# A change to a kernel

A Trainium2 kernel in raw Bass. Each change is traced through the code before it is run; then its result is given, and at the end why.

## The inputs

The reference program's inputs, by name, type and shape:

~~~text
x: float32 [4, 256, 256]
itok_B_1_2: int32 [4]
itok_B_17_1546: int32 [4]
_lenS: int32 [4]
L0_cond_W_down: float32 [3, 256, 128]
L0_cond_b_down: float32 [3, 128]
L0_cond_W_up: float32 [3, 128, 256]
L0_cond_b_up: float32 [3, 256]
L0_cond_gamma: float32 [3, 256]
L0_cond_beta: float32 [3, 256]
L1_cond_Wq: float32 [256, 256]
L1_cond_Wk: float32 [256, 256]
L1_cond_Wv: float32 [256, 256]
L1_cond_Wp: float32 [256, 256]
L1_cond_bp: float32 [256]
L1_cond_cW1: float32 [256, 1024]
L1_cond_cb1: float32 [1024]
L1_cond_cW2: float32 [1024, 256]
L1_cond_cb2: float32 [256]
L1_cond_mW1: float32 [512, 1024]
L1_cond_mb1: float32 [1024]
L1_cond_mW2: float32 [1024, 256]
L1_cond_mb2: float32 [256]
L2_cond_W_down: float32 [3, 256, 128]
L2_cond_b_down: float32 [3, 128]
L2_cond_W_up: float32 [3, 128, 256]
L2_cond_b_up: float32 [3, 256]
L2_cond_ln_w: float32 [3, 256]
L2_cond_ln_b: float32 [3, 256]
L3_cond_W_down: float32 [3, 256, 128]
L3_cond_b_down: float32 [3, 128]
L3_cond_W_up: float32 [3, 128, 256]
L3_cond_b_up: float32 [3, 256]
L3_cond_gamma: float32 [3, 256]
L3_cond_beta: float32 [3, 256]
~~~

## The kernel

This version passes the check below. Parts that the changes do not touch are left out, as marked.

~~~python
from contextlib import ExitStack
import concourse.bass as bass
from concourse import mybir
P = 128
F32 = mybir.dt.float32
F32R = mybir.dt.float32r
I32 = mybir.dt.int32
ALU = mybir.AluOpType
ACT = mybir.ActivationFunctionType
AX_X = mybir.AxisListType.X
B, S, V = 4, 256, 256
KF = V // P
TT = S // P
CB = 2
NC = B // CB
CT = CB * S
HT = 4 * V // P
E = 3
LN_EPS = 1e-5
HI, LO = 0, 1
PASSES = ((HI, HI), (HI, LO), (LO, HI))
PIECE = 512
RAW_SLOTS = 6
ADP_SLOTS = 4
HID_SLOTS = 3
RING = 6
LAYERS = (0, 2, 3)
BD = {0: 0, 2: 5, 3: 10}
GAMMA = {0: 1, 2: 6}
BETA = {0: 3, 2: 8}
EV = 11
CB1, MB1, BP, CB2, MB2 = 0, HT, 2 * HT, 2 * HT + KF, 2 * HT + 2 * KF
SV = 2 * HT + 3 * KF
def splitter(piece):
    kind, i = piece
    if kind == "x" or (kind == "adp" and i[0] == 0) or (kind == "mn" and i < 2):
        return "AV"
    return "P"
def order():
    o = []
    def split(kind, i):
        o.append(("W", (kind, i)))
    for b in range(2):
        split("x", b)
        split("adp", (0, b))
        o.append(("D", (0, b)))
    split("mn", 2)
    split("mn", 3)
    chain = [("D",), ("U",), ("N",), ("MN",), ("T",), ("Y",), ("S", "E", "V"), ("PT",), ("A",)]
    weights = iter(range(20))
    done = {("D", 0), ("D", 1)}
    for step in range(B + len(chain)):
        for k in reversed(range(len(chain))):
            b = step - k
            if not 0 <= b < B:
                continue
            for kind in chain[k]:
                if (kind, b) in done:
                    continue
                if kind == "MN":
                    if b < 2:
                        o.append(("MN", b))
                    continue
                if kind == "D":
                    split("x", b)
                    split("adp", (0, b))
                    if b == 2:
                        split("mn", 0)
                        split("mn", 1)
                o.append((kind, (0, b) if kind in "DUNT" else b))
        if step >= 1:
            for i in range(2 if step < 9 else 1):
                n = next(weights, None)
                if n is not None:
                    split("w", n)
    late = [("W", ("w", n)) for n in weights]
    adapters = [("W", ("adp", (l, b))) for c in range(NC) for b in range(CB * c, CB * c + CB) for l in (2, 3)]
    def tail(bs):
        seq = [("D", 2), ("U", 2), ("N", 2), ("T", 2), ("D", 3), ("U", 3), ("F", 3)]
        out = []
        for step in range(len(seq) + len(bs) - 1):
            for k in reversed(range(len(seq))):
                if 0 <= step - k < len(bs):
                    out.append((seq[k][0], (seq[k][1], bs[step - k])))
        return out
    for c in range(NC):
        fill = late + adapters[:4] if c == 0 else []
        work = tail(range(0, CB)) if c == 1 else []
        mlp = []
        for ht in range(HT):
            mlp.append([("H1", (c, ht))] + ([("CMS", (c, ht - 1))] if ht else []))
        mlp.append([("CMS", (c, HT - 1)), ("CE", c)])
        mlp.append([("H2A", (c, 0)), ("H2A", (c, 1)), ("H2A", (c, 2)), ("H2B", (c, 0))])
        for ht in range(1, HT):
            nxt = [("H2A", (c, ht + 2))] if ht + 2 < HT else []
            mlp.append([("H2B", (c, ht)), ("MOD", (c, ht - 1))] + nxt)
        mlp.append([("MOD", (c, HT - 1))] + [("ME", b) for b in range(CB * c, CB * c + CB)])
        per = -(-len(work) // (len(mlp) - 3)) if work else 0
        for i, group in enumerate(mlp):
            o.extend(group)
            for _ in range(2):
                if fill:
                    o.append(fill.pop(0))
            if i >= 1 and work:
                o.extend(work[:per])
                del work[:per]
            if c == 1 and 9 <= i and adapters[4:]:
                o.append(adapters.pop(4))
        o.extend(fill + work)
        if c == 0:
            adapters = adapters
    o.extend(adapters[4:])
    o.extend(tail(range(CB, B)))
    assert len(set(o)) == len(o)
    return o
def build(nc, roles, codes, xs, weights, adapters, expert_vecs, expert_rows, vecs, out):
    ORDER = order()
    PIECES = [(*i, splitter(i)) for kind, i in ORDER if kind == "W"]
    nth_of, seen = {}, {}
    for kind, i in ORDER:
        seen[kind] = seen.get(kind, 0) + 1
        nth_of[(kind, i)] = seen[kind]
    def nth(kind, i):
        return nth_of[(kind, i)]
    bank_of, before = {}, {}
    last, n = [None] * RING, 0
    for kind, i in ORDER:
        if kind in ("D", "U", "T", "MN", "Y", "V", "S", "PT", "A", "H1", "H2A"):
            bank_of[(kind, i)] = n % RING
            before[(kind, i)] = last[n % RING]
            last[n % RING] = (kind, i)
            n += 1
    def hid(phase, c, ht):
        return (c * 2 + phase) * HT + ht
    slot_of, split_count, prev_in_slot = {}, {}, {}
    users = [None] * RAW_SLOTS
    counts = {"AV": 0, "P": 0}
    for n, (kind, i, who) in enumerate(PIECES):
        slot_of[(kind, i)] = n % RAW_SLOTS
        prev_in_slot[(kind, i)] = users[n % RAW_SLOTS]
        users[n % RAW_SLOTS] = (kind, i)
    who_of = {(k, i): w for k, i, w in PIECES}
    for kind, i in ORDER:
# ... lines 144 to 146 left out
    use_of_slot = {}
    for n, (kind, i, _) in enumerate(PIECES):
        use_of_slot[(kind, i)] = n // RAW_SLOTS + 1
# ... lines 150 to 152 left out
    with ExitStack() as ctx:
        def sb(name, shape, dt=F32):
            return ctx.enter_context(nc.sbuf_tensor(name, shape, dt))
        def sem(name):
            return ctx.enter_context(nc.semaphore(name))
        raw = sb("raw", [P, RAW_SLOTS, PIECE])
# ... lines 159 to 162 left out
        adp = sb("adp", [P, 2, ADP_SLOTS, PIECE], F32R)
        mn = sb("mn", [P, 2, 2, KF, V], F32R)
        xin = sb("xin", [P, 2, 2, KF, S], F32R)
        xmid = sb("xmid", [P, 2, 2, KF, S], F32R)
        res = sb("res", [P, B, KF, S])
        qk = sb("qk", [P, 2, KF, S], F32R)
        vv = sb("vv", [P, 2, 2, TT, V], F32R)
        prob = sb("prob", [P, TT, S])
# ... lines 171 to 173 left out
        hidden_full = sb("hidden_full", [P, 2, CT])
# ... lines 175 to 177 left out
        yn = sb("yn", [P, 2, TT, V])
        full = sb("full", [P, KF, S])
        gb = sb("gb", [P, 2, 2, V])
        rows = sb("rows", [P, 2, 3, V], F32R)
        ones_row = sb("ones_row", [P, B, P], F32R)
        ident_r = sb("ident_r", [P, P], F32R)
        ident = ident_r[:, :].bitcast(F32)
        ev = sb("ev", [P, B, EV])
        sv = sb("sv", [P, SV])
# ... lines 187 to 202 left out
        ring = [ctx.enter_context(nc.psum_tensor(f"ring{i}", [P, 512], F32)) for i in range(RING)]
        acc = ctx.enter_context(nc.psum_tensor("acc", [P, KF, CT], F32))
        def bank(kind, i, two=2):
            return ring[bank_of[(kind, i)]][:, :].rearrange("p (a b) -> p a b", a=two)
        s_raw = [sem(f"raw_landed{i}") for i in range(RAW_SLOTS)]
        s_vec, s_code, s_rows = sem("vecs_landed"), sem("codes_landed"), sem("rows_landed")
        s_ev = sem("expert_vecs_landed")
        s_gb = [sem(f"gamma_beta_landed{i}") for i in range(2)]
        s_out = sem("out_landed")
        act_w, dve_w, pool_hi, pool_w = sem("act_W_hi"), sem("dve_W_lo"), sem("pool_W_hi"), sem("pool_W_lo")
        pool_zero, pool_const = sem("pool_zeros"), sem("pool_constants")
        dve_const, dve_rows, dve_link = sem("dve_constants"), sem("dve_rows"), sem("dve_link")
        pe = {k: sem(f"pe_{k}") for k in ("D", "U", "T", "MN", "Y", "V", "S", "PT", "A", "hidden", "hidden_used")}
        act = {k: sem(f"act_{k}") for k in ("D", "N", "T", "MN", "Y", "V", "E", "PT", "A", "hidden", "CE")}
# ... lines 217 to 220 left out
        def freed(step):
# ... lines 222 to 238 left out
            return [(act["hidden"], 2 * (m + 1))]
        def split_done(piece):
            return (dve_w if who_of[piece] == "AV" else pool_w), split_count[piece]
        def split_target(piece, part):
            kind, i = piece
            if kind == "x":
                return xin[:, part, i % 2, :, :].rearrange("p a b -> p (a b)")
            if kind == "adp":
                return adp[:, part, adp_slot[i], :]
            if kind == "mn":
                return w4[:, part, 2 * i:2 * i + 2, :].rearrange("p a b -> p (a b)")
            if i < 4:
                return w1[:, part, 2 * i:2 * i + 2, :, :].rearrange("p a b c -> p (a b c)")
            if i < 8:
                return w2[:, part, 2 * (i - 4):2 * (i - 4) + 2, :].rearrange("p a b -> p (a b)")
            if i < 16:
                return w3[:, part, i - 8, :, :].rearrange("p a b -> p (a b)")
            return w4[:, part, 2 * (i - 16):2 * (i - 16) + 2, :].rearrange("p a b -> p (a b)")
        def target_free(piece):
            kind, i = piece
            if kind == "x" and i >= 2:
                return [(pe["U"], nth("U", (0, i - 2)))]
            if kind == "adp" and adp_before[i]:
                return [(pe["U"], nth("U", adp_before[i]))]
            if kind == "w" and i >= 16:
                return [(pe["MN"], 2)]
            return []
        def layer_in(l, b, part):
            return (xmid if l == 3 else xin)[:, part, b % 2]
        def attn_of(b, part, kf):
            return attn[:, b // CB, part, kf, (b % CB) * S:(b % CB + 1) * S]
        def pair(kind, i, part):
            return {"MN": mn[:, part, i % 2], "Y": qk[:, part], "V": vv[:, part, i % 2],
                    "PT": probT[:, part]}[kind]
        def layer_out(l, b):
            return res[:, b] if l == 0 else full
        li = {l: n for n, l in enumerate(LAYERS)}
        block = ctx.enter_context(nc.Block())
        @block.sync
        def _(sp):
            role = [sp.value_load(roles[0:1, b:b + 1], min_val=0, max_val=E - 1) for b in range(B)]
            def load(kind, i):
                slot = slot_of[(kind, i)]
                if prev_in_slot[(kind, i)]:
                    sp.wait_ge(*split_done(prev_in_slot[(kind, i)]))
                if kind == "adp":
                    src = adapters[bass.ds(role[i[1]] + E * li[i[0]], 1), :, :].rearrange("o p n -> p (o n)")
                else:
                    src = weights[{"mn": 0, "w": 4}[kind] + i, :, :]
                sp.dma_start(raw[:, slot, :], src).then_inc(s_raw[slot], 16)
            def gamma_beta(b):
                if b >= 2:
                    sp.wait_ge(dve["F"], 2 * nth("F", (3, b - 2)))
                sp.dma_start(gb[:, b % 2, :, :].rearrange("p a v -> p (a v)"),
                             expert_rows[bass.ds(role[b], 1), 3 * V:5 * V].partition_broadcast(P)
                             .rearrange("p o n -> p (o n)")).then_inc(s_gb[b % 2], 16)
            for n, (kind, i, _) in enumerate(PIECES):
                if kind != "x":
                    load(kind, i)
                if n == 1:
                    for b in range(B):
                        sp.dma_start(ev[:, b, :], expert_vecs[bass.ds(role[b], 1), :, :]
                                     .rearrange("o p n -> p (o n)")).then_inc(s_ev, 16)
                    for b in range(B):
                        sp.dma_start(full[b:b + 1, :, :].rearrange("p a b -> p (a b)"),
                                     expert_rows[bass.ds(role[b], 1), 0:2 * V]).then_inc(s_rows, 16)
                        sp.dma_start(yn[b:b + 1, 0, 0, :],
                                     expert_rows[bass.ds(role[b], 1), 2 * V:3 * V]).then_inc(s_rows, 16)
                if n == 20:
                    gamma_beta(0)
                    gamma_beta(1)
            for kind, i in ORDER:
                if kind != "F":
                    continue
                b = i[1]
                for tt in range(TT):
                    sp.wait_ge(dve["F"], TT * (nth("F", i) - 1) + tt + 1)
                    sp.dma_start(out[b, tt * P:(tt + 1) * P, :], res[:, b, tt, :]).then_inc(s_out, 16)
                if b < 2:
                    gamma_beta(b + 2)
            sp.wait_ge(s_out, 16 * B * TT)
        @block.gpsimd
        def _(pool):
            link = [0]
            def step(ins):
                link[0] += 1
                ins.then_inc(pool_eps, 1)
                pool.wait_ge(pool_eps, link[0])
            eye = yn[:, 1, 0, 0:P]
            pool.memset(eye, 0.0).then_inc(pool_zero, 1)
            pool.memset(prob[:, :, :], 1.0).then_inc(pool_zero, 1)
            pool.memset(mhalf[:, :], -0.5).then_inc(pool_const, 1)
            pool.iota(feat_i[:, :], pattern=[[P, KF]], base=0, channel_multiplier=1).then_inc(pool_const, 1)
            pool.wait_ge(pool_zero, 2)
            pool.affine_select(out=eye, in_=eye, compare_op=ALU.not_equal, fill=1.0, base=0,
                               pattern=[[-1, P]], channel_multiplier=1).then_inc(pool_const, 1)
            for b in range(B):
                pool.affine_select(out=prob[:, b // 2, (b % 2) * P:(b % 2 + 1) * P],
                                   in_=prob[:, b // 2, (b % 2) * P:(b % 2 + 1) * P],
                                   compare_op=ALU.is_equal, fill=0.0, base=-b,
                                   pattern=[[0, P]], channel_multiplier=1).then_inc(pool_const, 1)
            for kind, i in ORDER:
                if kind == "W" and who_of[i] == "P":
                    slot = slot_of[i]
                    pool.wait_ge(s_raw[slot], 16 * use_of_slot[i])
                    for s, v in target_free(i):
                        pool.wait_ge(s, v)
                    pool.tensor_scalar(split_target(i, HI), raw[:, slot, :], 1.0, 0.0, ALU.mult, ALU.add)\
                        .then_inc(pool_hi, 1)
                    pool.wait_ge(pool_hi, split_count[i])
                    pool.tensor_tensor(split_target(i, LO), raw[:, slot, :], split_target(i, HI).bitcast(F32),
                                       ALU.subtract).then_inc(pool_w, 1)
                if kind == "U":
                    n = li[i[0]]
                    pool.wait_ge(dve["U"], nth("U", i))
                    pool.tensor_tensor(rstd[:, n, i[1], :], veps[:, n, i[1], :], mhalf[:, :], ALU.pow)\
                        .then_inc(pool_rstd, 1)
        @block.scalar
        def _(a):
            for b in range(B):
                slot = slot_of[("x", b)]
                if prev_in_slot[("x", b)]:
                    continue
                a.dma_start(raw[:, slot, :], xs[b, :, :]).then_inc(s_raw[slot], 16)
            a.dma_start(code_i[:, :], codes.partition_broadcast(P).rearrange("p o n -> p (o n)")).then_inc(s_code, 16)
            a.dma_start(sv[:, :], vecs).then_inc(s_vec, 16)
            late_x = [b for b in range(B) if prev_in_slot[("x", b)]]
            def gelu_pair(hi, whole, src, bias, done):
                a.activation(hi, src, ACT.Gelu, bias=bias).then_inc(done, 1)
                a.activation(whole, src, ACT.Gelu, bias=bias).then_inc(done, 1)
            for kind, i in ORDER:
                if kind == "W" and who_of[i] == "AV":
                    slot = slot_of[i]
                    a.wait_ge(s_raw[slot], 16 * use_of_slot[i])
                    for s, v in target_free(i):
                        a.wait_ge(s, v)
                    a.activation(split_target(i, HI), raw[:, slot, :], ACT.Copy).then_inc(act_w, 1)
                    for b in late_x:
                        if prev_in_slot[("x", b)] == i:
                            a.wait_ge(*split_done(i))
                            s2 = slot_of[("x", b)]
                            a.dma_start(raw[:, s2, :], xs[b, :, :]).then_inc(s_raw[s2], 16)
                elif kind == "D":
                    l, b = i
                    k = nth("D", i)
                    if k == 1:
                        a.wait_ge(s_ev, 16 * B)
# ... lines 386 to 463 left out
        def _(v):
            link = [0]
            def step(ins):
                link[0] += 1
                ins.then_inc(dve_link, 1)
                v.wait_ge(dve_link, link[0])
            v.wait_ge(pool_const, 3 + B)
            v.tensor_copy(ident_r[:, :], yn[:, 1, 0, 0:P]).then_inc(dve_rows, 1)
            v.tensor_copy(ones_row[:, :, :].rearrange("p b n -> p (b n)"),
                          prob[:, :, :].rearrange("p a b -> p (a b)")).then_inc(dve_const, 1)
            def bias_rows():
                v.memset(rows[:, :, :, :].bitcast(F32), 0.0).then_inc(dve_link, 1)
                link[0] += 1
                v.wait_ge(dve_link, link[0])
                v.wait_ge(s_rows, 32 * B)
                v.tensor_copy(rows[0:B, HI, 0:2, :], full[0:B, :, :]).then_inc(dve_link, 1)
                v.tensor_copy(rows[0:B, HI, 2, :], yn[0:B, 0, 0, :]).then_inc(dve_link, 1)
                link[0] += 2
                v.wait_ge(dve_link, link[0])
                step(v.tensor_tensor(rows[0:B, LO, 0:2, :], full[0:B, :, :], rows[0:B, HI, 0:2, :].bitcast(F32),
                                     ALU.subtract))
                v.tensor_tensor(rows[0:B, LO, 2, :], yn[0:B, 0, 0, :], rows[0:B, HI, 2, :].bitcast(F32),
                                ALU.subtract).then_inc(dve_rows, 1)
            def cms_biases():
                v.wait_ge(s_code, 16)
                v.wait_ge(s_vec, 16)
                step(v.tensor_copy(code_f[:, :], code_i[:, :]))
                step(v.tensor_copy(feat_f[:, :], feat_i[:, :]))
                for kf in range(KF):
                    step(v.tensor_scalar(cbias[:, kf, :], code_f[:, :], feat_f[:, kf:kf + 1],
                                         sv[:, CB2 + kf:CB2 + kf + 1], ALU.is_equal, ALU.add))
                    ins = v.tensor_scalar(rbias[:, kf, :], cbias[:, kf, :], sv[:, MB2 + kf:MB2 + kf + 1], None, ALU.add)
                    if kf == 0:
                        step(ins)
                ins.then_inc(dve_const, 1)
            for kind, i in ORDER:
                if kind == "W" and who_of[i] == "AV":
                    v.wait_ge(act_w, split_count[i])
                    v.tensor_tensor(split_target(i, LO), raw[:, slot_of[i], :], split_target(i, HI).bitcast(F32),
                                    ALU.subtract).then_inc(dve_w, 1)
                elif kind == "D":
                    k = nth("D", i)
                    if k == 1:
                        bias_rows()
                    v.wait_ge(act["D"], 2 * k)
                    v.tensor_tensor(act_h[:, k % 2, LO, :], act_full[:, :], act_h[:, k % 2, HI, :].bitcast(F32),
                                    ALU.subtract).then_inc(dve["D"], 1)
                elif kind == "U":
                    l, b = i
# ... lines 513 to 542 left out
                    v.tensor_copy(xmid[:, HI, b % 2], layer_out(l, b)[:, :, :]).then_inc(dve["T"], 1)
# ... lines 544 to 546 left out
                elif kind in ("MN", "Y", "V", "PT"):
                    v.wait_ge(act[kind], nth(kind, i))
                    v.tensor_tensor(pair(kind, i, LO), bank(kind, i), pair(kind, i, HI).bitcast(F32),
                                    ALU.subtract).then_inc(dve[kind], 1)
                elif kind == "S":
                    v.wait_ge(pe["S"], nth("S", i))
                    step(v.tensor_reduce(smax[:, i, :], bank("S", i), AX_X, ALU.max))
                    v.tensor_scalar(nmax[:, i, :], smax[:, i, :], -V ** -0.5, None, ALU.mult).then_inc(dve["max"], 1)
                elif kind == "E":
                    v.wait_ge(act["E"], TT * nth("E", i))
# ... lines 557 to 560 left out
                    if i == B - 1:
                        cms_biases()
# ... lines 563 to 565 left out
                        v.scalar_tensor_tensor(out=attn_of(i, LO, kf), in0=bank("A", i)[:, kf, :],
                                               scalar=sv[:, BP + kf:BP + kf + 1], in1=attn_of(i, HI, kf).bitcast(F32),
                                               op0=ALU.add, op1=ALU.subtract).then_inc(dve["A"], 1)
# ... lines 569 to 605 left out
                    v.tensor_scalar(res[:, i], res[:, i], 0.0, 1.0, ALU.max, ALU.min).then_inc(dve["ME"], 1)
# ... lines 607 to 609 left out
                elif kind == "F":
# ... lines 611 to 614 left out
                    v.wait_ge(s_gb[b % 2], 16 * (b // 2 + 1))
                    for tt in range(TT):
                        step(v.scalar_tensor_tensor(out=res[:, b, tt, :], in0=bank("U", i)[:, tt, :],
                                                    scalar=mv[:, n, b, tt, 0:1], in1=gb[:, b % 2, 0, :],
                                                    op0=ALU.subtract, op1=ALU.mult))
# ... lines 620 to 623 left out
        def _(t):
            def take(step):
                if before[step]:
                    for s, n in freed(before[step]):
                        t.wait_ge(s, n)
            def products(out, pairs):
                todo = [(lhs(p), rhs(q)) for lhs, rhs in pairs for p, q in PASSES]
                for n, (l, r) in enumerate(todo):
                    ins = t.matmul(out, l, r, start=(n == 0), stop=(n == len(todo) - 1))
                return ins
            for kind, i in ORDER:
# ... lines 635 to 649 left out
                elif kind == "U":
# ... lines 651 to 655 left out
                    for tt in range(TT):
                        o = bank("U", i)[:, tt, :]
                        t.matmul(o, ones_row[:, b, :], rows[:, HI, li[l], :], start=True, stop=False)
                        t.matmul(o, ones_row[:, b, :], rows[:, LO, li[l], :], start=False, stop=False)
# ... lines 660 to 773 left out
def kernel(**inputs):
# ... lines 775 to 779 left out
    def tiles(w):
        return w.reshape(w.shape[0] // P, P, w.shape[1]).transpose(1, 0, 2)
    def columns(*vecs):
        return np.concatenate([u.reshape(-1, P).T for u in vecs], axis=1)
    def cut(w):
        return w.reshape(P, -1, PIECE).transpose(1, 0, 2)
    def hidden_tiles(w):
        k, h = w.shape
        return w.reshape(k // P, P, h // P, P).transpose(1, 2, 0, 3).reshape(P, -1)
    weights = np.concatenate([
        np.stack([tiles(a["L1_cond_" + n].T if n != "Wp" else a["L1_cond_Wp"]).reshape(P, PIECE)
                  for n in ("Wq", "Wk", "Wv", "Wp")]),
        cut(hidden_tiles(a["L1_cond_cW1"])), cut(tiles(a["L1_cond_cW2"]).reshape(P, -1)),
        cut(hidden_tiles(a["L1_cond_mW1"])), cut(tiles(a["L1_cond_mW2"]).reshape(P, -1))])
    adapters = np.stack([
        np.concatenate([tiles(a[f"L{l}_cond_W_down"][e]).reshape(P, -1), a[f"L{l}_cond_W_up"][e]], axis=1)
        for l in LAYERS for e in range(E)])
    expert_vecs = np.stack([columns(
        a["L0_cond_b_down"][e], a["L0_cond_gamma"][e], a["L0_cond_beta"][e],
        a["L2_cond_b_down"][e], a["L2_cond_ln_w"][e], a["L2_cond_ln_b"][e],
        a["L3_cond_b_down"][e]) for e in range(E)])
    expert_rows = np.concatenate([a["L0_cond_b_up"], a["L2_cond_b_up"], a["L3_cond_b_up"],
                                  a["L3_cond_gamma"], a["L3_cond_beta"]], axis=1)
    vecs = columns(*(a["L1_cond_" + n] for n in ("cb1", "mb1", "bp", "cb2", "mb2")))
    xs = a["x"].transpose(0, 2, 1).reshape(B, KF, P, S).transpose(0, 2, 1, 3).reshape(B, P, KF * S)
    arrays = {
        "roles": a["itok_B_1_2"].reshape(1, B), "codes": a["itok_B_17_1546"].reshape(1, B),
        "xs": xs, "weights": weights, "adapters": adapters, "expert_vecs": expert_vecs,
# ... lines 808 to 810 left out
    args = [nc.dram_tensor(k, v.shape, mybir.dt.from_np(v.dtype), kind="ExternalInput").ap()
            for k, v in arrays.items()]
    out = nc.dram_tensor("out_x", out_shape, F32, kind="ExternalOutput").ap()
# ... lines 814 to 817 left out
~~~

## The check

Each version is built for the chip and then run in the instruction-level simulator with its race detector on. The run must end, and the outputs must be finite and agree with the reference within bounds. A version can fail by a data race, a semaphore race, a deadlock, NaN or inf, wrong values, a read of memory that it has not written, or a refusal by the build. The simulator fills memory that was never written with NaN and refuses most reads of bytes that still belong to an earlier tile.

## Change 1, to the kernel above

~~~diff
--- before.py
+++ after.py
@@ -18,6 +18,7 @@
 E = 3
 LN_EPS = 1e-5
 HI, LO = 0, 1
+LO_ROW = 32
 PASSES = ((HI, HI), (HI, LO), (LO, HI))
 PIECE = 512
 RAW_SLOTS = 6
@@ -33,87 +34,88 @@
 SV = 2 * HT + 3 * KF
 def splitter(piece):
     kind, i = piece
-    if kind == "x" or (kind == "adp" and i[0] == 0) or (kind == "mn" and i < 2):
+    if kind == "x" or (kind == "adp" and i[0] == 0) or (kind == "mn" and i >= 2):
         return "AV"
     return "P"
+def diagonals(chain, n):
+    for d in range(len(chain) + n - 1):
+        yield [(kind, d - k) for k in reversed(range(len(chain))) if 0 <= d - k < n for kind in chain[k]]
 def order():
     o = []
     def split(kind, i):
         o.append(("W", (kind, i)))
-    for b in range(2):
-        split("x", b)
-        split("adp", (0, b))
-        o.append(("D", (0, b)))
-    split("mn", 2)
-    split("mn", 3)
-    chain = [("D",), ("U",), ("N",), ("MN",), ("T",), ("Y",), ("S", "E", "V"), ("PT",), ("A",)]
+    split("mn", 0)
+    split("mn", 1)
+    split("x", 0)
+    split("adp", (0, 0))
+    split("x", 1)
+    o.append(("D", (0, 0)))
+    split("adp", (0, 1))
+    o.append(("ROWS", 0))
+    split("x", 2)
+    o.append(("D", (0, 1)))
     weights = iter(range(20))
-    done = {("D", 0), ("D", 1)}
-    for step in range(B + len(chain)):
-        for k in reversed(range(len(chain))):
-            b = step - k
-            if not 0 <= b < B:
-                continue
-            for kind in chain[k]:
-                if (kind, b) in done:
-                    continue
-                if kind == "MN":
-                    if b < 2:
-                        o.append(("MN", b))
-                    continue
-                if kind == "D":
-                    split("x", b)
-                    split("adp", (0, b))
-                    if b == 2:
-                        split("mn", 0)
-                        split("mn", 1)
-                o.append((kind, (0, b) if kind in "DUNT" else b))
-        if step >= 1:
-            for i in range(2 if step < 9 else 1):
-                n = next(weights, None)
-                if n is not None:
-                    split("w", n)
-    late = [("W", ("w", n)) for n in weights]
-    adapters = [("W", ("adp", (l, b))) for c in range(NC) for b in range(CB * c, CB * c + CB) for l in (2, 3)]
-    def tail(bs):
-        seq = [("D", 2), ("U", 2), ("N", 2), ("T", 2), ("D", 3), ("U", 3), ("F", 3)]
-        out = []
-        for step in range(len(seq) + len(bs) - 1):
-            for k in reversed(range(len(seq))):
-                if 0 <= step - k < len(bs):
-                    out.append((seq[k][0], (seq[k][1], bs[step - k])))
-        return out
+    for d, steps in enumerate(diagonals([("U",), ("N",), ("T",), ("Y",), ("S", "E", "V"), ("PT",), ("A",)], B)):
+        for kind, b in steps:
+            o.append((kind, (0, b) if kind in "UNT" else b))
+        if d == 0:
+            split("adp", (0, 2))
+            o.append(("D", (0, 2)))
+            split("x", 3)
+            split("mn", 2)
+            split("mn", 3)
+        if d == 1:
+            split("adp", (0, 3))
+            o.append(("D", (0, 3)))
+            o.append(("MN", 0))
+        if d == 2:
+            o.append(("MN", 1))
+        for _ in range(1 if d < 4 else 2):
+            split("w", next(weights))
+    o.append(("CB", 0))
+    later = [("W", ("w", n)) for n in weights] + [("W", ("adp", (l, b))) for b in range(CB) for l in (2, 3)]
+    last = [("W", ("adp", (l, b))) for b in range(CB, B) for l in (2, 3)]
+    def adapters(bs):
+        chain = [[("D", 2)], [("U", 2)], [("N", 2)], [("T", 2)], [("D", 3)], [("U", 3)], [("F", 3)]]
+        return [(kind, (l, bs[j])) for steps in diagonals(chain, len(bs)) for (kind, l), j in steps]
+    mlp = []
     for c in range(NC):
-        fill = late + adapters[:4] if c == 0 else []
-        work = tail(range(0, CB)) if c == 1 else []
-        mlp = []
+        ends = [("MOD", (c - 1, HT - 2)), ("MOD", (c - 1, HT - 1))] if c else []
         for ht in range(HT):
-            mlp.append([("H1", (c, ht))] + ([("CMS", (c, ht - 1))] if ht else []))
-        mlp.append([("CMS", (c, HT - 1)), ("CE", c)])
-        mlp.append([("H2A", (c, 0)), ("H2A", (c, 1)), ("H2A", (c, 2)), ("H2B", (c, 0))])
-        for ht in range(1, HT):
-            nxt = [("H2A", (c, ht + 2))] if ht + 2 < HT else []
-            mlp.append([("H2B", (c, ht)), ("MOD", (c, ht - 1))] + nxt)
-        mlp.append([("MOD", (c, HT - 1))] + [("ME", b) for b in range(CB * c, CB * c + CB)])
-        per = -(-len(work) // (len(mlp) - 3)) if work else 0
-        for i, group in enumerate(mlp):
-            o.extend(group)
-            for _ in range(2):
-                if fill:
-                    o.append(fill.pop(0))
-            if i >= 1 and work:
-                o.extend(work[:per])
-                del work[:per]
-            if c == 1 and 9 <= i and adapters[4:]:
-                o.append(adapters.pop(4))
-        o.extend(fill + work)
-        if c == 0:
-            adapters = adapters
-    o.extend(adapters[4:])
-    o.extend(tail(range(CB, B)))
+            use = [("CMS", (c, ht - 2))] if ht >= 2 else ends[ht:ht + 1]
+            mlp.append([("H1", (c, ht))] + use)
+            if c and ht == 1:
+                mlp[-1] += [("ME", b) for b in range(CB * (c - 1), CB * c)]
+        mlp.append([("H2A", (c, 0)), ("CMS", (c, HT - 2))])
+        mlp.append([("H2A", (c, 1)), ("CMS", (c, HT - 1)), ("CE", c)])
+        mlp.append([("H2A", (c, 2)), ("H2A", (c, 3))])
+        for ht in range(HT):
+            mlp.append([("H2B", (c, ht))])
+            if ht >= 2:
+                mlp[-1].append(("MOD", (c, ht - 2)))
+            if 1 <= ht and ht + 3 < HT:
+                mlp[-1].append(("H2A", (c, ht + 3)))
+    mlp.append([("MOD", (NC - 1, HT - 2))])
+    mlp.append([("MOD", (NC - 1, HT - 1))] + [("ME", b) for b in range(CB * (NC - 1), B)])
+    work = adapters(range(CB))
+    first = len(mlp) // 2 + 1
+    for n, group in enumerate(mlp):
+        o.extend(group)
+        if n > first and work:
+            left = len(mlp) - n
+            k = -(-len(work) // left)
+            o.extend(work[:k])
+            del work[:k]
+        for _ in range(2):
+            if later:
+                o.append(later.pop(0))
+        if n > first + 6 and last:
+            o.append(last.pop(0))
+    o.extend(later + work + last)
+    o.extend(adapters(range(CB, B)))
     assert len(set(o)) == len(o)
     return o
-def build(nc, roles, codes, xs, weights, adapters, expert_vecs, expert_rows, vecs, out):
+def build(nc, roles, codes, xs, weights, adapters0, adapters, expert_rows, vecs, out):
     ORDER = order()
     PIECES = [(*i, splitter(i)) for kind, i in ORDER if kind == "W"]
     nth_of, seen = {}, {}
@@ -122,31 +124,41 @@
         nth_of[(kind, i)] = seen[kind]
     def nth(kind, i):
         return nth_of[(kind, i)]
+    needed_until = {"U": ("N", "F"), "S": ("E",), "H2A": ("H2B",)}
+    where = {step: n for n, step in enumerate(ORDER)}
     bank_of, before = {}, {}
-    last, n = [None] * RING, 0
-    for kind, i in ORDER:
+    last, free_at = [None] * RING, [n - RING for n in range(RING)]
+    for n, (kind, i) in enumerate(ORDER):
         if kind in ("D", "U", "T", "MN", "Y", "V", "S", "PT", "A", "H1", "H2A"):
-            bank_of[(kind, i)] = n % RING
-            before[(kind, i)] = last[n % RING]
-            last[n % RING] = (kind, i)
-            n += 1
+            k = min(range(RING), key=lambda m: free_at[m])
+            bank_of[(kind, i)], before[(kind, i)] = k, last[k]
+            last[k] = (kind, i)
+            free_at[k] = next(where[(q, i)] for q in needed_until.get(kind, (kind,)) if (q, i) in where)
+            assert free_at[k] >= n
     def hid(phase, c, ht):
         return (c * 2 + phase) * HT + ht
-    slot_of, split_count, prev_in_slot = {}, {}, {}
-    users = [None] * RAW_SLOTS
+    place_of, place_before, landing = {}, {}, {}
+    users, n = {}, 0
+    for kind, i, who in PIECES:
+        if kind == "x":
+            place = ("res", i)
+        elif kind == "mn" and i >= 2:
+            place = ("gb", i - 2)
+        else:
+            place = ("raw", n % RAW_SLOTS)
+            n += 1
+        place_of[(kind, i)] = place
+        before_it = users.setdefault(place, [])
+        place_before[(kind, i)] = before_it[-1] if before_it else None
+        before_it.append((kind, i))
+        landing[(kind, i)] = 16 * len(before_it)
     counts = {"AV": 0, "P": 0}
-    for n, (kind, i, who) in enumerate(PIECES):
-        slot_of[(kind, i)] = n % RAW_SLOTS
-        prev_in_slot[(kind, i)] = users[n % RAW_SLOTS]
-        users[n % RAW_SLOTS] = (kind, i)
+    split_count = {}
     who_of = {(k, i): w for k, i, w in PIECES}
     for kind, i in ORDER:
         if kind == "W":
             counts[who_of[i]] += 1
             split_count[i] = counts[who_of[i]]
-    use_of_slot = {}
-    for n, (kind, i, _) in enumerate(PIECES):
-        use_of_slot[(kind, i)] = n // RAW_SLOTS + 1
     adp_pieces = [i for k, i, _ in PIECES if k == "adp"]
     adp_slot = {i: n % ADP_SLOTS for n, i in enumerate(adp_pieces)}
     adp_before = {i: (adp_pieces[n - ADP_SLOTS] if n >= ADP_SLOTS else None) for n, i in enumerate(adp_pieces)}
@@ -155,7 +167,7 @@
             return ctx.enter_context(nc.sbuf_tensor(name, shape, dt))
         def sem(name):
             return ctx.enter_context(nc.semaphore(name))
-        raw = sb("raw", [P, RAW_SLOTS, PIECE])
+        raw = sb("raw", [P, RAW_SLOTS, PIECE + EV])
         w1 = sb("w1", [P, 2, HT, KF, P], F32R)
         w2 = sb("w2", [P, 2, HT, V], F32R)
         w3 = sb("w3", [P, 2, HT, 2 * KF, P], F32R)
@@ -178,7 +190,7 @@
         yn = sb("yn", [P, 2, TT, V])
         full = sb("full", [P, KF, S])
         gb = sb("gb", [P, 2, 2, V])
-        rows = sb("rows", [P, 2, 3, V], F32R)
+        rows = sb("rows", [P, 3, V], F32R)
         ones_row = sb("ones_row", [P, B, P], F32R)
         ident_r = sb("ident_r", [P, P], F32R)
         ident = ident_r[:, :].bitcast(F32)
@@ -206,7 +218,7 @@
             return ring[bank_of[(kind, i)]][:, :].rearrange("p (a b) -> p a b", a=two)
         s_raw = [sem(f"raw_landed{i}") for i in range(RAW_SLOTS)]
         s_vec, s_code, s_rows = sem("vecs_landed"), sem("codes_landed"), sem("rows_landed")
-        s_ev = sem("expert_vecs_landed")
+        s_x = [sem(f"x_landed{b}") for b in range(B)]
         s_gb = [sem(f"gamma_beta_landed{i}") for i in range(2)]
         s_out = sem("out_landed")
         act_w, dve_w, pool_hi, pool_w = sem("act_W_hi"), sem("dve_W_lo"), sem("pool_W_hi"), sem("pool_W_lo")
@@ -239,6 +251,16 @@
             return [(act["hidden"], 2 * (m + 1))]
         def split_done(piece):
             return (dve_w if who_of[piece] == "AV" else pool_w), split_count[piece]
+        def source(piece):
+            where, n = place_of[piece]
+            if where == "res":
+                return res[:, n].rearrange("p a b -> p (a b)")
+            if where == "gb":
+                return gb[:, n].rearrange("p a b -> p (a b)")
+            return raw[:, n, 0:PIECE]
+        def landed(piece):
+            where, n = place_of[piece]
+            return {"res": s_x, "gb": s_gb, "raw": s_raw}[where][n], landing[piece]
         def split_target(piece, part):
             kind, i = piece
             if kind == "x":
@@ -276,35 +298,45 @@
         block = ctx.enter_context(nc.Block())
         @block.sync
         def _(sp):
-            role = [sp.value_load(roles[0:1, b:b + 1], min_val=0, max_val=E - 1) for b in range(B)]
+            role = {}
             def load(kind, i):
-                slot = slot_of[(kind, i)]
-                if prev_in_slot[(kind, i)]:
-                    sp.wait_ge(*split_done(prev_in_slot[(kind, i)]))
+                piece = (kind, i)
+                if place_before[piece]:
+                    sp.wait_ge(*split_done(place_before[piece]))
                 if kind == "adp":
-                    src = adapters[bass.ds(role[i[1]] + E * li[i[0]], 1), :, :].rearrange("o p n -> p (o n)")
+                    l, b = i
+                    if b not in role:
+                        role[b] = sp.value_load(roles[0:1, b:b + 1], min_val=0, max_val=E - 1)
+                    if l == 0:
+                        dst = raw[:, place_of[piece][1], :]
+                        src = adapters0[bass.ds(role[b], 1), :, :].rearrange("o p n -> p (o n)")
+                    else:
+                        dst = source(piece)
+                        src = adapters[bass.ds(role[b] + E * (li[l] - 1), 1), :, :].rearrange("o p n -> p (o n)")
                 else:
+                    dst = source(piece)
                     src = weights[{"mn": 0, "w": 4}[kind] + i, :, :]
-                sp.dma_start(raw[:, slot, :], src).then_inc(s_raw[slot], 16)
+                s, _ = landed(piece)
+                sp.dma_start(dst, src).then_inc(s, 16)
             def gamma_beta(b):
                 if b >= 2:
                     sp.wait_ge(dve["F"], 2 * nth("F", (3, b - 2)))
+                else:
+                    sp.wait_ge(*split_done(("mn", 2 + b)))
                 sp.dma_start(gb[:, b % 2, :, :].rearrange("p a v -> p (a v)"),
                              expert_rows[bass.ds(role[b], 1), 3 * V:5 * V].partition_broadcast(P)
                              .rearrange("p o n -> p (o n)")).then_inc(s_gb[b % 2], 16)
-            for n, (kind, i, _) in enumerate(PIECES):
-                if kind != "x":
-                    load(kind, i)
-                if n == 1:
+            loads = [(kind, i) for kind, i, _ in PIECES if kind != "x"]
+            for piece in sorted(loads, key=lambda q: 0 if q in (("adp", (0, 0)), ("adp", (0, 1))) else 1):
+                if piece[0] == "mn" and piece[1] < 2:
+                    continue
+                load(*piece)
+                if piece == ("adp", (0, 2)):
+                    role[3] = sp.value_load(roles[0:1, 3:4], min_val=0, max_val=E - 1)
                     for b in range(B):
-                        sp.dma_start(ev[:, b, :], expert_vecs[bass.ds(role[b], 1), :, :]
-                                     .rearrange("o p n -> p (o n)")).then_inc(s_ev, 16)
-                    for b in range(B):
-                        sp.dma_start(full[b:b + 1, :, :].rearrange("p a b -> p (a b)"),
-                                     expert_rows[bass.ds(role[b], 1), 0:2 * V]).then_inc(s_rows, 16)
-                        sp.dma_start(yn[b:b + 1, 0, 0, :],
-                                     expert_rows[bass.ds(role[b], 1), 2 * V:3 * V]).then_inc(s_rows, 16)
-                if n == 20:
+                        sp.dma_start(hidden_full[b:b + 1, :, :].rearrange("p a b -> p (a b)")[:, 0:3 * V],
+                                     expert_rows[bass.ds(role[b], 1), 0:3 * V]).then_inc(s_rows, 16)
+                if piece == ("w", 16):
                     gamma_beta(0)
                     gamma_beta(1)
             for kind, i in ORDER:
@@ -326,27 +358,28 @@
                 pool.wait_ge(pool_eps, link[0])
             eye = yn[:, 1, 0, 0:P]
             pool.memset(eye, 0.0).then_inc(pool_zero, 1)
-            pool.memset(prob[:, :, :], 1.0).then_inc(pool_zero, 1)
+            pool.memset(prob[:, :, :], 0.0).then_inc(pool_zero, 1)
             pool.memset(mhalf[:, :], -0.5).then_inc(pool_const, 1)
             pool.iota(feat_i[:, :], pattern=[[P, KF]], base=0, channel_multiplier=1).then_inc(pool_const, 1)
             pool.wait_ge(pool_zero, 2)
             pool.affine_select(out=eye, in_=eye, compare_op=ALU.not_equal, fill=1.0, base=0,
                                pattern=[[-1, P]], channel_multiplier=1).then_inc(pool_const, 1)
             for b in range(B):
-                pool.affine_select(out=prob[:, b // 2, (b % 2) * P:(b % 2 + 1) * P],
-                                   in_=prob[:, b // 2, (b % 2) * P:(b % 2 + 1) * P],
-                                   compare_op=ALU.is_equal, fill=0.0, base=-b,
-                                   pattern=[[0, P]], channel_multiplier=1).then_inc(pool_const, 1)
+                part = prob[:, b // 2, (b % 2) * P:(b % 2 + 1) * P]
+                for n, row in enumerate((b, LO_ROW + b)):
+                    pool.wait_ge(pool_zero, 2 + n * (b + 1))
+                    pool.affine_select(out=part, in_=part, compare_op=ALU.not_equal, fill=1.0, base=-row,
+                                       pattern=[[0, P]], channel_multiplier=1)\
+                        .then_inc(pool_zero if n == 0 else pool_const, 1)
             for kind, i in ORDER:
                 if kind == "W" and who_of[i] == "P":
-                    slot = slot_of[i]
-                    pool.wait_ge(s_raw[slot], 16 * use_of_slot[i])
+                    pool.wait_ge(*landed(i))
                     for s, v in target_free(i):
                         pool.wait_ge(s, v)
-                    pool.tensor_scalar(split_target(i, HI), raw[:, slot, :], 1.0, 0.0, ALU.mult, ALU.add)\
+                    pool.tensor_scalar(split_target(i, HI), source(i), 1.0, 0.0, ALU.mult, ALU.add)\
                         .then_inc(pool_hi, 1)
                     pool.wait_ge(pool_hi, split_count[i])
-                    pool.tensor_tensor(split_target(i, LO), raw[:, slot, :], split_target(i, HI).bitcast(F32),
+                    pool.tensor_tensor(split_target(i, LO), source(i), split_target(i, HI).bitcast(F32),
                                        ALU.subtract).then_inc(pool_w, 1)
                 if kind == "U":
                     n = li[i[0]]
@@ -355,34 +388,29 @@
                         .then_inc(pool_rstd, 1)
         @block.scalar
         def _(a):
-            for b in range(B):
-                slot = slot_of[("x", b)]
-                if prev_in_slot[("x", b)]:
-                    continue
-                a.dma_start(raw[:, slot, :], xs[b, :, :]).then_inc(s_raw[slot], 16)
+            def load_x(b):
+                a.dma_start(res[:, b].rearrange("p a b -> p (a b)"), xs[b, :, :]).then_inc(s_x[b], 16)
+            load_x(0)
+            load_x(1)
+            for i in range(2):
+                s, _ = landed(("mn", i))
+                a.dma_start(source(("mn", i)), weights[i, :, :]).then_inc(s, 16)
+            load_x(2)
+            load_x(3)
+            a.dma_start(sv[:, :], vecs).then_inc(s_vec, 16)
             a.dma_start(code_i[:, :], codes.partition_broadcast(P).rearrange("p o n -> p (o n)")).then_inc(s_code, 16)
-            a.dma_start(sv[:, :], vecs).then_inc(s_vec, 16)
-            late_x = [b for b in range(B) if prev_in_slot[("x", b)]]
             def gelu_pair(hi, whole, src, bias, done):
                 a.activation(hi, src, ACT.Gelu, bias=bias).then_inc(done, 1)
                 a.activation(whole, src, ACT.Gelu, bias=bias).then_inc(done, 1)
             for kind, i in ORDER:
                 if kind == "W" and who_of[i] == "AV":
-                    slot = slot_of[i]
-                    a.wait_ge(s_raw[slot], 16 * use_of_slot[i])
+                    a.wait_ge(*landed(i))
                     for s, v in target_free(i):
                         a.wait_ge(s, v)
-                    a.activation(split_target(i, HI), raw[:, slot, :], ACT.Copy).then_inc(act_w, 1)
-                    for b in late_x:
-                        if prev_in_slot[("x", b)] == i:
-                            a.wait_ge(*split_done(i))
-                            s2 = slot_of[("x", b)]
-                            a.dma_start(raw[:, s2, :], xs[b, :, :]).then_inc(s_raw[s2], 16)
+                    a.activation(split_target(i, HI), source(i), ACT.Copy).then_inc(act_w, 1)
                 elif kind == "D":
                     l, b = i
                     k = nth("D", i)
-                    if k == 1:
-                        a.wait_ge(s_ev, 16 * B)
                     a.wait_ge(pe["D"], k)
                     if k >= 2:
                         a.wait_ge(dve["D"], k - 1)
@@ -472,18 +500,13 @@
             v.tensor_copy(ones_row[:, :, :].rearrange("p b n -> p (b n)"),
                           prob[:, :, :].rearrange("p a b -> p (a b)")).then_inc(dve_const, 1)
             def bias_rows():
-                v.memset(rows[:, :, :, :].bitcast(F32), 0.0).then_inc(dve_link, 1)
-                link[0] += 1
-                v.wait_ge(dve_link, link[0])
-                v.wait_ge(s_rows, 32 * B)
-                v.tensor_copy(rows[0:B, HI, 0:2, :], full[0:B, :, :]).then_inc(dve_link, 1)
-                v.tensor_copy(rows[0:B, HI, 2, :], yn[0:B, 0, 0, :]).then_inc(dve_link, 1)
-                link[0] += 2
-                v.wait_ge(dve_link, link[0])
-                step(v.tensor_tensor(rows[0:B, LO, 0:2, :], full[0:B, :, :], rows[0:B, HI, 0:2, :].bitcast(F32),
-                                     ALU.subtract))
-                v.tensor_tensor(rows[0:B, LO, 2, :], yn[0:B, 0, 0, :], rows[0:B, HI, 2, :].bitcast(F32),
-                                ALU.subtract).then_inc(dve_rows, 1)
+                step(v.memset(rows[:, :, :].bitcast(F32), 0.0))
+                v.wait_ge(s_rows, 16 * B)
+                landed_rows = hidden_full[0:B, :, :].rearrange("p a b -> p (a b)")[:, 0:3 * V]
+                flat = rows[:, :, :].rearrange("p l n -> p (l n)")
+                step(v.tensor_copy(flat[0:B, :], landed_rows))
+                v.tensor_tensor(flat[LO_ROW:LO_ROW + B, :], landed_rows, flat[0:B, :].bitcast(F32), ALU.subtract)\
+                    .then_inc(dve_rows, 1)
             def cms_biases():
                 v.wait_ge(s_code, 16)
                 v.wait_ge(s_vec, 16)
@@ -499,12 +522,12 @@
             for kind, i in ORDER:
                 if kind == "W" and who_of[i] == "AV":
                     v.wait_ge(act_w, split_count[i])
-                    v.tensor_tensor(split_target(i, LO), raw[:, slot_of[i], :], split_target(i, HI).bitcast(F32),
+                    if i[0] == "adp":
+                        step(v.tensor_copy(ev[:, i[1][1], :], raw[:, place_of[i][1], PIECE:PIECE + EV]))
+                    v.tensor_tensor(split_target(i, LO), source(i), split_target(i, HI).bitcast(F32),
                                     ALU.subtract).then_inc(dve_w, 1)
                 elif kind == "D":
                     k = nth("D", i)
-                    if k == 1:
-                        bias_rows()
                     v.wait_ge(act["D"], 2 * k)
                     v.tensor_tensor(act_h[:, k % 2, LO, :], act_full[:, :], act_h[:, k % 2, HI, :].bitcast(F32),
                                     ALU.subtract).then_inc(dve["D"], 1)
@@ -548,6 +571,10 @@
                     v.wait_ge(act[kind], nth(kind, i))
                     v.tensor_tensor(pair(kind, i, LO), bank(kind, i), pair(kind, i, HI).bitcast(F32),
                                     ALU.subtract).then_inc(dve[kind], 1)
+                elif kind == "ROWS":
+                    bias_rows()
+                elif kind == "CB":
+                    cms_biases()
                 elif kind == "S":
                     v.wait_ge(pe["S"], nth("S", i))
                     step(v.tensor_reduce(smax[:, i, :], bank("S", i), AX_X, ALU.max))
@@ -558,8 +585,6 @@
                     for tt in range(TT):
                         v.tensor_scalar(prob[:, tt, :], prob[:, tt, :], rsum[:, i, tt:tt + 1], None, ALU.mult)\
                             .then_inc(dve["E"], 1)
-                    if i == B - 1:
-                        cms_biases()
                 elif kind == "A":
                     v.wait_ge(act["A"], KF * nth("A", i))
                     for kf in range(KF):
@@ -612,7 +637,7 @@
                     n = li[l]
                     k = nth("F", i)
                     v.wait_ge(pool_rstd, nth("U", i))
-                    v.wait_ge(s_gb[b % 2], 16 * (b // 2 + 1))
+                    v.wait_ge(s_gb[b % 2], 16 * (b // 2 + 2))
                     for tt in range(TT):
                         step(v.scalar_tensor_tensor(out=res[:, b, tt, :], in0=bank("U", i)[:, tt, :],
                                                     scalar=mv[:, n, b, tt, 0:1], in1=gb[:, b % 2, 0, :],
@@ -655,8 +680,7 @@
                         t.wait_ge(dve_const, 1)
                     for tt in range(TT):
                         o = bank("U", i)[:, tt, :]
-                        t.matmul(o, ones_row[:, b, :], rows[:, HI, li[l], :], start=True, stop=False)
-                        t.matmul(o, ones_row[:, b, :], rows[:, LO, li[l], :], start=False, stop=False)
+                        t.matmul(o, ones_row[:, b, :], rows[:, li[l], :], start=True, stop=False)
                         for p in (HI, LO):
                             for kf in range(KF):
                                 t.matmul(o[:, kf * P:(kf + 1) * P], layer_in(l, b, p)[:, kf, tt * P:(tt + 1) * P],
@@ -794,17 +818,17 @@
     adapters = np.stack([
         np.concatenate([tiles(a[f"L{l}_cond_W_down"][e]).reshape(P, -1), a[f"L{l}_cond_W_up"][e]], axis=1)
         for l in LAYERS for e in range(E)])
-    expert_vecs = np.stack([columns(
+    adapters0 = np.stack([np.concatenate([adapters[e], columns(
         a["L0_cond_b_down"][e], a["L0_cond_gamma"][e], a["L0_cond_beta"][e],
         a["L2_cond_b_down"][e], a["L2_cond_ln_w"][e], a["L2_cond_ln_b"][e],
-        a["L3_cond_b_down"][e]) for e in range(E)])
+        a["L3_cond_b_down"][e])], axis=1) for e in range(E)])
     expert_rows = np.concatenate([a["L0_cond_b_up"], a["L2_cond_b_up"], a["L3_cond_b_up"],
                                   a["L3_cond_gamma"], a["L3_cond_beta"]], axis=1)
     vecs = columns(*(a["L1_cond_" + n] for n in ("cb1", "mb1", "bp", "cb2", "mb2")))
     xs = a["x"].transpose(0, 2, 1).reshape(B, KF, P, S).transpose(0, 2, 1, 3).reshape(B, P, KF * S)
     arrays = {
         "roles": a["itok_B_1_2"].reshape(1, B), "codes": a["itok_B_17_1546"].reshape(1, B),
-        "xs": xs, "weights": weights, "adapters": adapters, "expert_vecs": expert_vecs,
+        "xs": xs, "weights": weights, "adapters0": adapters0, "adapters": adapters[E:],
         "expert_rows": expert_rows, "vecs": vecs}
     arrays = {f"in_{k}": np.ascontiguousarray(v) for k, v in arrays.items()}
     nc = bacc.Bacc("TRN2", target_bir_lowering=False, num_devices=1, dynamic_dma_scratch_size=1024)
~~~

### Trace

1. The diff, in order.
- `LO_ROW = 32`. `splitter` moves mn 0,1 to Pool and mn 2,3 to ACT/DVE.
- `order()` is rewritten. `ROWS` and `CB` are new steps, x2 comes before D(0,1), and CMS and MOD lag by two.
- Ring banks are chosen by `free_at`. Each piece has a place: res for x, gb for mn 2,3, raw otherwise.
- `raw` rows gain EV columns and `rows` loses its HI/LO axis. `s_ev` goes and `s_x` comes.
- SP loads adapters0, rows land in `hidden_full`, and gamma_beta waits for mn splits.
- Pool writes ones at rows b and 32+b. ACT loads x, mn0 and mn1. DVE copies ev. F waits `b // 2 + 2`. U drops one matmul per tt. The host arrays change to match.

2. Places. The order opens mn0 raw0, mn1 raw1, x0, adp00 raw2, x1, adp01 raw3, x2, adp02 raw4, x3, mn2 gb0, mn3 gb1, w0 raw5, adp03 raw0, w1 raw1. ACT issues mn0 to `s_raw[0]`. SP issues adp03 to the same semaphore only after `split_done(("mn",0))`, pool_w>=1, and Pool had waited for 16. The two DMAs never share the semaphore in flight, which is the danger the Trainium skill's DMA page warns of. `landing` gives 32 for adp03.

3. gb. mn2 brings `s_gb[0]` to 16. gamma_beta(0) waits for its dve_w count, then reaches 32, and gamma_beta(2) reaches 48. F for b=0 waits 16*2=32 and for b=2 waits 48. DVE's low split waits act_w, so ACT's read is also over before gb is overwritten. Counts agree.

4. Does x landing in res collide with the layer output? `layer_out(0,b)` is res[:,b]. Its writer needs U(0,b), which needs D(0,b), which needs the split of x b by both engines. The exact waits of D and N are left out; the data chain gives the order.

5. ev. Who writes it now that `a.wait_ge(s_ev, 16 * B)` is gone? adp(0,b) lands 523 columns. ACT waits for the landing, DVE waits act_w, and `step(v.tensor_copy(ev[:, i[1][1], :], ...PIECE:PIECE + EV))` completes before dve_w rises. The PE D step consumes that adapter and ACT reads the bias after pe["D"]. The missing wait is replaced. adapters0 is 256+256+11 = 523 wide, matching `raw[:, slot, :]`.

6. Roles. adp00 and adp01 load first, then adp02, so roles 0 to 2 exist. `role[3]` is loaded before the row loop. `adapters[E:]` is indexed by role+3*(li-1), maximum 2+3=5 of 6. Host dictionary order equals the `build` argument order.

7. ones_row. Trips: b=0 waits 2, select at row 0 raises pool_zero to 3, and the second waits 3. b=1 waits 2, then 4. b=3's second waits 6. Each second wait needs every earlier pool_zero increment, so it cannot be met early. pool_const ends at 3+4=7, as DVE expects. `not_equal` with base -row puts 1 only at that partition over zeros.

8. Bias rows. The memset zeroes all partitions, rows 0:4 get HI, rows 32:36 get LO. Both inputs of the subtract start in quadrant 0 and only the output in quadrant 1. The Trainium skill's VectorE page ties its hang to two SBUF inputs in different quadrants, so this is clear of it. Each dependent operation is waited through `step`. One K=128 matmul then sums HI+LO. dve_rows still rises twice. `hidden_full` has 1024 columns against 768 used, and its first gelu write comes after U, hence after the rows were read.

9. Can ACT at x2 deadlock? It waits pe["U"]>=1 before its own D(0,1). PE does D(0,0), D(0,1), U(0,0). PE D(0,1) needs x1 and adp01, both split earlier. U(0,0) needs D(0,0)'s activations and DVE's ROWS, both before x2 in those streams. x3 waits for U(0,1); ACT's D(0,1) is behind it, PE has D(0,2) first with x2 and adp02 split, then U(0,1). Banks so far are D00:0, D01:1, U0:2, D02:3, U1:4, so neither step waits for a bank. No cycle.

10. act_h has two halves. D k=3 needs U 1 finished and D k=4 needs U 2. The x2 and x3 waits on ACT already impose exactly those, whatever the omitted ACT lines do.

11. Ring pressure. A bank still live when chosen would hang PE. U lives to N in the next diagonal, with N placed before the next U: one live. H2A 0,1,2,3 are live before H2B0: four. After H2B0 three remain, and from ht=1 on each H2B(ht) precedes H2A(ht+3). In chunk 1, U(2,1) at group 26 lasts to N at 28, and U(3,0) at 31 to F at 33. At most five live with one left for transient steps. Six banks hold it.

12. Hidden slots, three. H1(ht) reuses the slot of ht-3, whose CMS follows H1(ht-1). H2B0 is index 8 and needs 5: CMS5 follows H1(7). H2B3 needs MOD0, after H2B2. H1(1,0) is 16 and needs 13, MOD5 after H2B7. H1(1,1) needs MOD6, placed after H1(1,0). H1(1,2) needs MOD7. All precede.

13. acc: MOD(0,7) and ME 0,1 precede CMS(1,0); CE precedes MOD0. H2A now precedes CE; whether it avoids CE's output is in left-out lines, though the split into H2A and H2B suggests that H2B carries it.

14. Pool and late adapters. mlp has 40 groups, first=21. Work runs one item per group from 22: D20, U20, D21, N20, U21, T20, N21, D30, T21, U30, D31, F30, U31, F31. Pieces (2,2),(3,2),(2,3),(3,3) come at 28 to 31. (3,2) waits for U(3,0), at 31: Pool has already made rstd for U20 and U21, and U30 needs nothing later from Pool. (3,3) follows U30 in Pool's stream and waits for U31 at 34; F30 has its rstd by then. No cycle. w16 to w19 wait pe MN>=2, well before group 0.

15. cms_biases at CB comes after A(3) and before the first CE, and dve_const still reaches 2. A's use of sv preceded cms_biases already for early batches; its wait lies in unseen lines. Space falls: +264 B raw, -3072 B rows.

16. MN's waits on changed owners are not shown. Both halves of each pair are split before MN0 in order, and `split_done` picks the owner's semaphore if it is used there. That is the leftover doubt. The riskiest printed access is the early x2 split into xin[0], closed by `return [(pe["U"], nth("U", (0, i - 2)))]`. No printed line yields a fault, so the forecast is a pass.

Verdict before the run: it passes the check (chance of passing: 77 in 100).

### Result

The version passed the check.

## Why change 1 passed

A near version failed with a data race:

~~~text
RaceCondition: Single-core race (core 0)
READ(gb) without proper synchronization with prior op WRITE(gb) that updates gamma_beta_landed0 to 48, but this READ only waited on gamma_beta_landed0 >= 32. The prior op is SDMA packets on HWDGE queue of SP (qSPDynamicHW) engines 0,1,2,3,4,5,6,7,8,9,10,11,12,13,14,15 (#42 on engine 0).
Prior Instruction I-261 :  SP DMACopy out=[dt.float32@gb_set:[[1024, 128], [1, 512]], R64[SP_bcreg0_lo:SP_bcreg0_hi]] in=[dt.float32@in_expert_rows_set:R[SP_tmp_259][[0, 128], [1, 512]], R64[SP_bcreg0_lo:SP_bcreg0_hi]] queue=qSPDynamicHW mode=Copy oob_is_err=True cce_op=AluOpType.bypass single_packet=False ant_dge_precooked=True  update:S[gamma_beta_landed0]+=16
[cut]
~~~

From that version to this one:

~~~diff
--- before.py
+++ after.py
@@ -638,5 +638,5 @@
                     k = nth("F", i)
                     v.wait_ge(pool_rstd, nth("U", i))
-                    v.wait_ge(s_gb[b % 2], 16 * (b // 2 + 1))
+                    v.wait_ge(s_gb[b % 2], 16 * (b // 2 + 2))
                     for tt in range(TT):
                         step(v.scalar_tensor_tensor(out=res[:, b, tt, :], in0=bank("U", i)[:, tt, :],
~~~

The semaphores `s_gb` now count an extra load. `place = ("gb", i - 2)` sends mn 2 and mn 3 into `gb` first, so each semaphore already stands at 16 before any gamma and beta. For batch 0 the row load brings `s_gb[0]` to 32, and for batch 2 to 48. The line `v.wait_ge(s_gb[b % 2], 16 * (b // 2 + 2))` asks for exactly 32 and 48.

The near version kept `16 * (b // 2 + 1)`. Its message names a READ of `gb` that waited for 32 while the prior WRITE updates `gamma_beta_landed0` to 48. That matches F of batch 2 against gamma_beta(2), I-261. The one differing line is that wait. By the same count its batch 0 wait of 16 is met by the mn 2 load alone, but the printed message does not name that pair.

The overwrites are held too. gamma_beta(0) and (1) wait `split_done(("mn", 2 + b))`. gamma_beta(2) and (3) wait `dve["F"]`.

The deciding rule comes from the message and the code: where the order rests on the landing semaphore, the reader must wait for the value that the last load produces, itself or through an engine that has waited for it, as DVE does through `act_w`. The Trainium skill's DMA page adds that only a DMA's full 16 shows that its data has landed.

The trace in hindsight. The forecast was right. Step 3 decided it: it counted 16, 32 and 48, and matched them to the waits of batches 0 and 2, the place where the near version raced.

Step 11 gives a true but loose bound in "At most five live with one left for transient steps": in chunk 1 the banks held across groups peak at four. These are H2A 0 to 3 at group 29, or three H2A with U(3,0) or U(3,1) later; D(3,0) at group 29 and D(3,1) at group 32 each make a brief fifth. The conclusion stands.

Steps 4, 10, 13, 15 and 16 rested partly on left-out lines, and step 11 on the partly omitted `freed`. The pass settles for the simulator that these, the MN waits and H2A before CE, raise no failure. It settles nothing about the chip.

To carry over. When a buffer and its landing semaphore are given an extra earlier load, recount every later wait on that semaphore, for the first and the last reuse, and check that each load waits for the readers of the one before it.
